# A change to a kernel

A Trainium2 kernel in raw Bass. Each change is traced through the code before it is run; then its result is given, and at the end why.

## The inputs

The reference program's inputs, by name, type and shape:

~~~text
x: float32 [8, 256, 512]
ctx_512: float32 [8, 256, 128]
L0_attn_W_qkv: float32 [512, 4096]
L0_attn_W_z: float32 [512, 2048]
L0_attn_W_b: float32 [512, 16]
L0_attn_W_a: float32 [512, 16]
L0_attn_conv_w: float32 [4096, 4]
L0_attn_dt_bias: float32 [16]
L0_attn_A_log: float32 [16]
L0_attn_norm_weight: float32 [128]
L0_attn_W_out: float32 [2048, 512]
L0_xattn_Wc: float32 [512, 512]
L0_xattn_bc: float32 [512]
L0_ffn_w_gate: float32 [2048, 512]
L0_ffn_w_up: float32 [2048, 512]
L0_ffn_w_down: float32 [512, 2048]
~~~

## The kernel

This version passes the check below. Parts that the changes do not touch are left out, as marked.

~~~python
from contextlib import ExitStack
import concourse.bass as bass
from concourse import mybir
F32 = mybir.dt.float32
F32R = mybir.dt.float32r
F16 = mybir.dt.float16
BF16 = mybir.dt.bfloat16
F8 = mybir.dt.float8e4
I32 = mybir.dt.int32
ALU = mybir.AluOpType
ACT = mybir.ActivationFunctionType
AX_X = mybir.AxisListType.X
P = 128
# ... lines 14 to 16 left out
HK, HV, DK = 8, 16, 128
PAIRS = B // 2
STEPS = HK * PAIRS
W_COLS = 6 * P
TAPS = 4
LEVELS = 6
H = P // 2
HALVES = (slice(0, H), slice(H, P))
# ... lines 25 to 27 left out
def bcast(ap, dim, n):
    u = ap.unsqueeze(dim)
    shape = list(u.shape)
    shape[dim] = n
    return u.to_broadcast(shape)
# ... lines 33 to 39 left out
def prepare(nc, ctx, ident, neg_half, x, W_b, W_a, conv_w, dt_bias, A_log, norm_weight):
    sh = Shared()
    def keep(name, shape, dt):
        return ctx.enter_context(nc.sbuf_tensor(name, shape, dt))
    sh.ident, sh.neg_half = ident, neg_half
    sh.ident16 = keep("ident16", [P, P], F16)
    sh.ones = keep("ones", [P, P], F32)
    sh.mask_ge = keep("mask_ge", [P, P], F32)
    sh.mask_gt = keep("mask_gt", [P, P], F32)
    sh.mask_lt = keep("mask_lt", [P, P], F32)
    sh.ones_r = keep("ones_r", [P, P], F32R)
    sh.mask_lt_r = keep("mask_lt_r", [P, P], F32R)
    sh.join_mask = keep("join_mask", [P, LEVELS, H], F16)
    sh.xn_hi = keep("xn_hi", [P, KT, B * T], F32R)
    sh.xn_lo = keep("xn_lo", [P, KT, B * T], F32R)
    sh.conv_half = keep("conv_half", [P, 4 * HK, TAPS], F32)
    sh.norm_half = keep("norm_half", [P, 1], F32)
    sh.gates = keep("gates", [P, 2 * (STEPS + 1), 16], F32)
    with ExitStack() as st:
        def sb(name, shape, dt):
            return st.enter_context(nc.sbuf_tensor(name, shape, dt))
        def ps(name, shape, dt):
            return st.enter_context(nc.psum_tensor(name, shape, dt))
        def sem(name):
            return st.enter_context(nc.semaphore(name))
# ... lines 65 to 102 left out
        R = TT // 2
        BEFORE = 2
        with nc.Block() as block:
# ... lines 106 to 123 left out
            def _(pool):
# ... lines 125 to 169 left out
                pool.wait_ge(const, 5 + 2 * (LEVELS + 1))
                pool.tensor_copy(sh.ident16[:, :], blocks[:, 0, :]).then_inc(const, 1)
                made = 6 + 2 * (LEVELS + 1)
                for rows in HALVES:
                    pool.wait_ge(const, made)
                    pool.tensor_tensor(sh.join_mask[rows, :, :], blocks[rows, 0:LEVELS, rows], blocks[rows, 1:LEVELS + 1, rows],
                                       ALU.subtract).then_inc(const, 1)
                    pool.wait_ge(const, made + 1)
                    pool.tensor_tensor(sh.join_mask[rows, :, :], sh.join_mask[rows, :, :],
                                       bcast(sh.ident16[rows, rows], 1, LEVELS), ALU.add).then_inc(const, 1)
                    made += 2
            @block.vector
            def _(dve):
# ... lines 183 to 227 left out
                dve.tensor_tensor(y[:, :, :], ps_ba[:, :, HV:], bcast(bias_row[:, :], 1, TT), ALU.add).then_inc(gate_dve, 1)
# ... lines 229 to 250 left out
                dve.tensor_tensor(g[:, :, :], y[:, :, :], bcast(e_alog[:, :], 1, TT), ALU.mult).then_inc(gate_dve, 1)
# ... lines 252 to 267 left out
            def _(pe):
# ... lines 269 to 283 left out
                pe.sem_inc(ba_ps, BEFORE)
# ... lines 285 to 304 left out
            def _(act):
                def copy_turned(i, odd):
                    for k in range(2):
# ... lines 308 to 310 left out
                        act.activation(xn_t[:, odd, k, :], ps_t[k][:, :], ACT.Copy).then_inc(xt_done, 1)
                def copy_gates(i, odd):
                    act.wait_ge(ba_ps, i + 1 + BEFORE)
                    act.activation(ba_t[:, bass.ds(2 * i, 2), :], ps_bat[odd][:, :, :], ACT.Copy).then_inc(ba_done, 1)
                act.sem_inc(ba_done, BEFORE)
# ... lines 316 to 324 left out
                act.activation(beta[:, :, :], ps_ba[:, :, 0:HV], ACT.Tanh, scale=0.5).then_inc(gate_act, 1)
# ... lines 326 to 328 left out
                act.activation(ya[:, :, :], ya[:, :, :], ACT.Exp, scale=-1.0).then_inc(gate_act, 1)
# ... lines 330 to 337 left out
def delta_rule(nc, sh, W_qkv, W_z, out_t):
    with ExitStack() as st:
        def sb(name, shape, dt):
            return st.enter_context(nc.sbuf_tensor(name, shape, dt))
        def ps(name, shape):
            return st.enter_context(nc.psum_tensor(name, shape, F32))
        def sem(name):
            return st.enter_context(nc.semaphore(name))
        N2 = 2 * T
        S = range(2)
# ... lines 348 to 350 left out
        FIRST = 1
# ... lines 352 to 357 left out
        qkv = sb("qkv", [P, 4, N2], F32)
        th = sb("th", [P, 2, N2], F32)
# ... lines 360 to 374 left out
        qk_off = [sb(f"qk_off{s}", [P, P], F32) for s in S]
        a_t = [sb(f"a_t{s}", [P, 4, P], F32) for s in S]
        ia_t = [sb(f"ia_t{s}", [P, 4, P], F32) for s in S]
# ... lines 378 to 383 stand in the diff
        i_less_r = [sb(f"i_less_r{s}", [P, 4, H], F16) for s in S]
        squared = [sb(f"squared{s}", [P, 4, P], F32) for s in S]
        inv_r = [sb(f"inv_r{s}", [P, 4, P], F32R) for s in S]
# ... lines 387 to 394 left out
        o_ss = [sb(f"o_ss{s}", [P, 4], F32) for s in S]
# ... lines 396 to 398 left out
        bank_a = [ps(f"bank_a{s}", [P, 4, P]) for s in S]
        bank_b = [ps(f"bank_b{s}", [P, 4, P]) for s in S]
        bank_c = [ps(f"bank_c{s}", [P, 4, P]) for s in S]
        w_in = [sem(f"w_in{i}") for i in range(RAW)]
        w_hi_done, w_lo_done = sem("w_hi_done"), sem("w_lo_done")
        proj_ps = sem("proj_ps")
        proj_ev = sem("proj_ev")
        conv = sem("conv")
# ... lines 407 to 413 stand in the diff
            return bank[:, 2 * which:2 * which + 2, :].rearrange("p a (h c) -> p (a h) c", h=2)
        kk_ps, qk_ps, d_ps, mask_done = two("kk_ps"), two("qk_ps"), two("d_ps"), two("mask_done")
        kk_done, qk_done, kk_off_done, qk_off_done = two("kk_done"), two("qk_done"), two("kk_off_done"), two("qk_off_done")
        decay_done, a_done, half_done, ia_done = two("decay_done"), two("a_done"), two("half_done"), two("ia_done")
        low_done, quarter_go, attn_done = two("low_done"), sem("quarter_go"), two("attn_done")
        v_ps, v_done, x0_done, t0_ps = two("v_ps"), two("v_done"), two("x0_done"), two("t0_ps")
        r_ps, r_done, x_ps, x_done, t_done = two("r_ps"), two("r_done"), two("x_ps"), two("x_done"), two("t_done")
# ... lines 421 to 423 left out
        o_ps, o0_done, o1_done, oss_done, ovar = two("o_ps"), two("o0_done"), two("o1_done"), two("oss_done"), two("ovar")
        opow, on_done, ot_ps, out_done, out_dma = two("opow"), two("on_done"), two("ot_ps"), two("out_done"), two("out_dma")
        with nc.Block() as zero:
            @zero.sync
            def _(sp):
# ... lines 429 to 431 left out
                for s in S:
                    sp.sem_inc(out_dma[s], 16 * FIRST)
            @zero.tensor
            def _(pe):
                pe.sem_inc(ss_ps, FIRST)
            @zero.scalar
            def _(act):
                for s in S:
                    act.sem_inc(o0_done[s], FIRST)
                act.sem_inc(proj_ev, BANKS)
                act.sem_inc(z_th_done, FIRST)
            @zero.gpsimd
            def _(pool):
# ... lines 445 to 448 left out
                for s in S:
                    pool.memset(o[s][:, :, :], 0.0)
                    pool.memset(inv_r[s][:, :, :].bitcast(F32), 0.0)
                pool.sem_inc(len_done, FIRST)
            @zero.vector
            def _(dve):
                dve.memset(conv_in[:, :, :, :], 0.0)
                for z in (z_raw, z_th):
# ... lines 457 to 462 stand in the diff
                    dve.sem_inc(done, FIRST)
        with nc.Block() as block:
            @block.sync
            def _(sp):
# ... lines 467 to 492 left out
                for s in S:
                    sp.wait_ge(out_dma[s], 16 * (STEPS + 2 + FIRST))
            @block.tensor
            def _(pe):
                def blocks(s):
                    return slice(T * s, T * s + P), slice(T * s + P, T * s + T), slice(T * s, T * s + T)
                def project(n, g, p, first, last):
                    tok = bass.ds(N2 * p, N2)
                    for part in range(first, last):
# ... lines 502 to 508 left out
                        pe.matmul(out, w_hi[:, k, cols], sh.xn_lo[:, k, tok], start=False, stop=False)
                        product = pe.matmul(out, w_hi[:, k, cols], sh.xn_hi[:, k, tok], start=False, stop=(k == KT - 1))
                        if k == KT - 1:
# ... lines 512 to 518 stand in the diff
                        pe.matmul(bank_b[s][:, :, :], sh.mask_lt_r[:, :], g_mask[s][:, 0, :, :], start=False,
                                  stop=True).then_inc(d_ps[s], 1)
                def key_scores(n, made):
# ... lines 522 to 527 stand in the diff
                        pe.matmul(bank_a[s][:, 2, :], k[:, b1], k[:, b1], start=True, stop=True).then_inc(kk_ps[s], 1)
                def query_scores(n):
# ... lines 530 to 535 stand in the diff
                def values(n):
                    pe.wait_ge(silu_done, 3 * n + 1)
                    for s in S:
                        pe.wait_ge(qk_off_done[s], n + 1)
                        for hb in range(4):
                            k, e = hb // 2, hb % 2
# ... lines 542 to 557 stand in the diff
                        if l == 0:
                            pe.wait_ge(o1_done[s], n + FIRST)
                        if l == LEVELS - 1:
                            pe.wait_ge(low_done[s], n + 1)
                        pe.sem_inc(quarter_go, 1)
                        for hb in range(4):
                            if l == LEVELS - 1:
                                last = pe.matmul(folded(bank_c[s])[H:, hb, :], a_low[s][0:H, hb, :], inv[s][0:H, hb, :],
                                                 start=True, stop=True)
                            else:
                                for rows in HALVES:
                                    last = pe.matmul(folded(bank_c[s])[rows, hb, :], a_half[s][rows, hb, :],
                                                     inv[s][rows, hb, :], start=True, stop=True)
                        last.then_inc(r_ps[s], 1)
# ... lines 572 to 583 stand in the diff
                                for rows in HALVES:
                                    pe.matmul(folded(bank_a[s])[rows, hb, :], inv_t[s][rows, hb, :],
                                              i_less_r[s][rows, hb, :], start=True, stop=True)
                            for hb in range(4):
                                for rows in HALVES:
                                    last = pe.matmul(folded(bank_a[s], 1)[rows, hb, :], i_less_r[s][rows, hb, :],
                                                     inv_t[s][rows, hb, :], start=True, stop=True)
                        last.then_inc(x_ps[s], 1)
                def solve(n, k, s):
                    if k == 0:
                        pe.wait_ge(v_done[s], n + 1)
                        pe.wait_ge(x_done[s], 2 * n + 2)
                    else:
                        pe.wait_ge(o0_done[s], n + 1 + FIRST)
                        pe.wait_ge(vr_done[s], n + 1)
                    for e in range(2):
                        last = pe.matmul(bank_c[s][:, e, :], inv_r[s][:, 2 * k + e, :], v_r[s][:, e, :],
                                         start=True, stop=True)
                    last.then_inc(w_ps[s], 1)
                def residual(n, k, s, projects):
                    pe.wait_ge(w0_done[s], 2 * n + k + 1)
                    if k == 0:
                        pe.wait_ge(ia_done[s], n + 1)
                        pe.wait_ge(*((decay_done[s], n + 2) if projects else (out_done[s], n + 1)))
# ... lines 608 to 613 left out
                def correct(n, k, s):
                    pe.wait_ge(res_done[s], 2 * n + k + 1 + FIRST)
# ... lines 616 to 624 left out
                def outputs(n, k, s):
                    pe.wait_ge(w_done[s], 2 * n + k + 1)
                    for e in range(2):
                        last = pe.matmul(bank_c[s][:, e, :], attn_t[s][:, 2 * k + e, :], w[s][:, 2 * k + e, :],
                                         start=True, stop=True)
# ... lines 630 to 635 stand in the diff
                    last.then_inc(ss_ps, 1)
                def to_channels(n, behind_values):
                    for s in S:
# ... lines 639 to 645 left out
                def step(n, g, p):
                    projects = p is not None
                    def parts(first, last):
# ... lines 649 to 655 stand in the diff
                    parts(5, 7)
                    level_r(n, 1)
                    values(n)
                    level_x(n, 1)
                    parts(7, 8)
                    level_r(n, 2)
                    parts(8, 9)
# ... lines 663 to 667 left out
                    parts(11, 12)
                    level_r(n, 4)
                    parts(12, 14)
                    level_x(n, 4)
                    parts(14, 16)
                    level_r(n, 5)
# ... lines 674 to 711 stand in the diff
                step(STEPS, None, None)
                to_channels(STEPS + 1, False)
            @block.scalar
            def _(act):
                def tile_copy(n, j):
                    act.wait_ge(proj_ps, TILES * n + j + 1)
                    src = proj[j % BANKS][:, :]
                    if j < 4:
                        by_batch = src.rearrange("p (b t) -> p b t", b=2)
                        act.wait_ge(conv, CONVS * n + FIRST)
                        act.activation(conv_in[:, j, :, TAPS - 1:], by_batch, ACT.Copy)
                        act.wait_ge(*((qk_ps[1], n + 1) if j < 2 else (v_ps[1], n + 1)))
                        act.activation(qkv[:, j, :].rearrange("p (b t) -> p b t", b=2), by_batch, ACT.Copy,
                                       scale=taps[:, j, TAPS - 1:]).then_inc(proj_ev, 1)
                    else:
                        act.wait_ge(z_done, n + 1 + FIRST)
                        act.activation(z_raw[:, j - 4, :], src, ACT.Copy).then_inc(proj_ev, 1)
# ... lines 729 to 742 stand in the diff
                        if used is not None:
                            act.wait_ge(attn_done[s], used)
                        act.activation(decay[s][:, :, :], bank_b[s][:, :, :], ACT.Exp).then_inc(decay_done[s], 1)
                def key_off(n, used):
                    for s in S:
                        act.wait_ge(kk_done[s], n + 1)
# ... lines 749 to 759 stand in the diff
                        act.wait_ge(v_ps[s], n + 1)
                        act.activation(v_r[s][:, :, :], bank_b[s][:, 0:2, :], ACT.Copy, scale=k_len[:, 2 * s:2 * s + 1])
                        act.activation(v[s][:, 0:2, :], bank_b[s][:, 0:2, :], ACT.Copy, scale=k_len[:, 2 * s:2 * s + 1])
                        act.activation(v[s][:, 2:4, :], bank_b[s][:, 2:4, :], ACT.Copy,
                                       scale=k_len[:, 2 * s + 1:2 * s + 2]).then_inc(v_done[s], 1)
                def step(n, project, next_g):
                    act.wait_ge(conv, CONVS * n + FIRST)
                    act.wait_ge(ss_ps, n + FIRST)
                    act.activation(th[:, :, :], qkv[:, 2:4, :], ACT.Tanh).then_inc(th_done, 1)
# ... lines 769 to 812 stand in the diff
                            act.activation(w[s][:, 2 * k:2 * k + 2, :], bank_c[s][:, 0:2, :],
                                           ACT.Copy).then_inc(w0_done[s], 1)
                    w_copy(0)
                    if project:
                        tile_copy(n, 3)
                        if next_g is not None:
                            split(next_g, 3)
                        tile_copy(n, 4)
                    for s in S:
                        act.wait_ge(o_ps[s], 2 * n + 1)
                        act.activation(o[s][:, 0:2, :], bank_c[s][:, 0:2, :], ACT.Copy).then_inc(o0_done[s], 1)
                    for s in S:
                        act.wait_ge(v2_done[s], n + 1)
                        act.activation(v_r[s][:, :, :], v[s][:, 2:4, :], ACT.Copy).then_inc(vr_done[s], 1)
                    for s in S:
                        for e in range(2):
                            last = act.activation(o_off[s][:, e, :], bank_b[s][:, 2 + e, :], ACT.Copy,
                                                  scale=gate_off[:, s, e:e + 1])
                        last.then_inc(off_done[s], 1)
                    w_copy(1)
                    if project:
                        key_off(n + 1, n + 1)
# ... lines 835 to 855 stand in the diff
                    at = 2 * k + j if j < 2 else CONVS // 4 * j + k
                    out = qkv[:, j, :].rearrange("p (b t) -> p b t", b=2)
                    if k == 0:
                        dve.wait_ge(proj_ev, TILES * n + j + 1 + BANKS)
                    else:
                        dve.wait_ge(conv, CONVS * n + (at - 1 if j < 2 else at) + FIRST)
                    dve.scalar_tensor_tensor(out=out, in0=conv_in[:, j, :, k:k + T], scalar=taps[:, j, k:k + 1], in1=out,
                                             op0=ALU.mult, op1=ALU.add).then_inc(conv, 1)
                def silu(n, i):
                    tiles, places = (slice(2, 4), slice(0, 2)) if i == 0 else (slice(i - 1, i), slice(i - 1, i))
                    dve.wait_ge(th_done, 2 * n + (1 if i == 0 else 2))
                    dve.scalar_tensor_tensor(out=qkv[:, tiles, :], in0=th[:, places, :], scalar=1.0, in1=qkv[:, tiles, :],
                                             op0=ALU.add, op1=ALU.mult).then_inc(silu_done, 1)
# ... lines 869 to 873 left out
                def variances(n):
                    for s in S:
                        dve.wait_ge(oss_done[s], n + 1)
# ... lines 877 to 880 left out
                def gated(n):
                    dve.wait_ge(z_done, n + FIRST)
                    for s in S:
                        dve.wait_ge(ot_ps[s], n + 1)
                        dve.wait_ge(out_dma[s], 16 * (n + FIRST))
# ... lines 886 to 888 left out
                def z_gate(n):
                    dve.wait_ge(z_th_done, n + FIRST)
# ... lines 891 to 894 left out
                def key_gate(n):
                    dve.wait_ge(ss_ps, n + FIRST)
                    dve.tensor_scalar(sumsq[:, :], bank_a[0][:, 3, 0:8], EPS, None, ALU.add).then_inc(ss_done, 1)
                    dve.wait_ge(ss_done, n)
                    dve.reciprocal(k_inv[:, :], sumsq[:, 4:8]).then_inc(inv_done, 1)
                    dve.wait_ge(inv_done, n)
                    dve.tensor_tensor(gate[:, :, :].rearrange("p s (k e) -> p s k e", k=2),
                                      sh.gates[:, bass.ds(2 * n, 2), 0:4].rearrange("p s (k e) -> p s k e", k=2),
                                      bcast(k_inv[:, :].rearrange("p (s k) -> p s k", k=2), 3, 2),
                                      ALU.mult).then_inc(gate_done, 1)
                def off_gate(n):
# ... lines 906 to 908 left out
                    dve.tensor_tensor(gate_off[:, :, 2:4], sh.gates[:, bass.ds(2 * n, 2), 6:8],
                                      bcast(k_inv[:, :].rearrange("p (s k) -> p s k", k=2)[:, :, 0], 2, 2),
                                      ALU.mult).then_inc(gate_done, 1)
                    for s in S:
                        dve.wait_ge(ovar[s], n)
                    dve.tensor_copy(q_eps_last[:, :], q_eps[:, :]).then_inc(eps_done, 1)
                    dve.wait_ge(eps_done, 2 * n - 1)
                    dve.tensor_scalar(q_eps[:, :], sumsq[:, 0:4], float(DK) * EPS, None, ALU.mult).then_inc(eps_done, 1)
                def key_diagonal(n, s):
                    dve.wait_ge(kk_ps[s], n + 1)
                    dve.tensor_tensor(kk_diag[s][:, :, :], bank_a[s][:, 0:3:2, :], bcast(sh.mask_gt[:, :], 1, 2),
                                      ALU.mult).then_inc(kk_done[s], 1)
                def matrix(n, s, used):
                    dve.wait_ge(kk_done[s], n + 1)
                    dve.wait_ge(decay_done[s], n + 1)
                    if used is not None:
                        dve.wait_ge(gate_done, 2 * used - 1)
                        dve.wait_ge(ia_done[s], used)
                        dve.wait_ge(low_done[s], used)
                    for hb in range(4):
                        last = dve.scalar_tensor_tensor(out=a_t[s][:, hb, :], in0=decay[s][:, hb, :],
# ... lines 930 to 935 stand in the diff
                                                 bcast(sh.ident[rows, rows], 1, 4), ALU.add)
                    last.then_inc(half_done[s], 1)
                    dve.wait_ge(half_done[s], n + 1)
# ... lines 939 to 944 stand in the diff
                                          ALU.mult).then_inc(qk_done[s], 1)
                    silu(n, 0)
                    def attention(s):
                        dve.wait_ge(qk_done[s], n + 1)
                        for hb in range(4):
                            last = dve.scalar_tensor_tensor(out=attn_t[s][:, hb, :], in0=decay[s][:, hb, :],
                                                            scalar=gate[:, s, hb:hb + 1], in1=qk_diag[s][:, hb // 2, :],
                                                            op0=ALU.mult, op1=ALU.mult)
                        last.then_inc(attn_done[s], 1)
                    def taps_of(*which):
                        if project:
                            for j, k in which:
                                tap(n, j, k)
                    for l in range(LEVELS):
                        for s in S:
                            dve.wait_ge(r_ps[s], LEVELS * n + l + 1)
# ... lines 961 to 963 left out
                            else:
                                dve.tensor_tensor(i_less_r[s][:, :, :], folded(bank_c[s]),
                                                  bcast(sh.join_mask[:, l + 1, :], 1, 4), ALU.mult).then_inc(r_done[s], 1)
# ... lines 967 to 972 left out
                        if l == 2:
                            taps_of((1, 0), (0, 1))
                        if l == 3:
                            taps_of((1, 1), (0, 2), (1, 2))
                        if l == 4:
                            gated(n)
                            if project:
                                silu(n, 1)
# ... lines 981 to 987 stand in the diff
                        for s in S:
                            dve.wait_ge(aw_ps[s], 2 * n + k + 1)
                            dve.tensor_tensor(resid[s][:, 0:2, :], v[s][:, 2 * k:2 * k + 2, :], bank_b[s][:, 0:2, :],
                                              ALU.subtract).then_inc(res_done[s], 1)
                    def add_correction(k, s):
# ... lines 993 to 1003 stand in the diff
                        add_correction(0, s)
                        dve.wait_ge(w_done[s], 2 * n + 1)
                        for e in range(2):
                            last = dve.tensor_scalar(w_decayed[s][:, e, :], w[s][:, e, :], gate_off[:, s, 2 + e:3 + e], None,
# ... lines 1008 to 1016 stand in the diff
                            last = dve.scalar_tensor_tensor(out=v[s][:, 2 + e, :], in0=bank_b[s][:, e, :],
# ... lines 1018 to 1040 stand in the diff
                for j in range(TILES):
                    split(j, j + 1)
# ... lines 1043 to 1048 stand in the diff
                    dve.tensor_copy(taps[:, 0:2, :], by_kind[:, :, bass.ds(g, 1), :].rearrange("p a h j -> p a (h j)"))
                    dve.tensor_copy(taps[:, 2:4, :], sh.conv_half[:, bass.ds(2 * HK + 2 * g, 2), :])
                    dve.drain()
# ... lines 1052 to 1055 left out
                for s in S:
                    dve.wait_ge(ovar[s], STEPS + 1)
                dve.wait_ge(eps_done, 2 * STEPS)
                dve.tensor_copy(q_eps_last[:, :], q_eps[:, :]).then_inc(eps_done, 1)
                dve.wait_ge(eps_done, 2 * STEPS + 1)
# ... lines 1061 to 1063 left out
            def _(pool):
                def normalise(n):
                    for s in S:
                        pool.wait_ge(ovar[s], n + 1)
                        pool.tensor_tensor(o_scale[s][:, :], o_var[s][:, :], sh.neg_half[:, 0:4], ALU.pow).then_inc(opow[s], 1)
                    for s in S:
# ... lines 1070 to 1081 stand in the diff
                        if used is not None:
                            pool.wait_ge(aw_ps[s], used)
                        pool.tensor_tensor(ia_t[s][:, :, :], a_t[s][:, :, :], bcast(sh.ident[:, :], 1, 4),
                                           ALU.add).then_inc(ia_done[s], 1)
# ... lines 1086 to 1100 stand in the diff
                        step(PAIRS * g + p, True)
                step(STEPS, False)
                normalise(STEPS + 1)
        clear_semaphores(nc, w_in[0], out_dma[1])
def attend(nc, ident, neg_half, x, ctx_in, out_t, W_out, Wc, bc, w_gate, w_up, w_down, x2_dram, xq_dram, wq_dram):
    HEADS, GROUPS, HD = 16, 4, 32
# ... lines 1107 to 1117 left out
    with ExitStack() as st:
        def sb(name, shape, dt):
            return st.enter_context(nc.sbuf_tensor(name, shape, dt))
        def sem(name):
            return st.enter_context(nc.semaphore(name))
        def two(name):
            return [sem(f"{name}{u}") for u in U]
# ... lines 1125 to 1178 left out
        wo_in = [sem(f"wo_in{i}") for i in range(4)]
        wo_hi_done, wo_lo_done = sem("wo_hi_done"), sem("wo_lo_done")
        wc_in, wc_ps, wc_t_done, wc_hi_done, wc_done = (sem("wc_in"), sem("wc_ps"), sem("wc_t_done"), sem("wc_hi_done"),
                                                        sem("wc_done"))
        k_zero, ctx_k_in, ctx_v_in, rep_done, k_ps, k_done = (sem("k_zero"), sem("ctx_k_in"), sem("ctx_v_in"),
                                                              sem("rep_done"), sem("k_ps"), sem("k_done"))
        o_in, o_hi_done, o_lo_done, o_used = two("o_in"), two("o_hi_done"), two("o_lo_done"), sem("o_used")
# ... lines 1186 to 1197 left out
        wq_in, wq_dma = [sem(f"wq_in{i}") for i in range(RAW)], two("wq_dma")
        wq_blocks, wq_scaled, wq_steps, wq_round, wq_done = (sem("wq_blocks"), sem("wq_scaled"), sem("wq_steps"),
                                                             sem("wq_round"), sem("wq_done"))
# ... lines 1201 to 1205 left out
        with nc.Block() as block:
            @block.sync
            def _(sp):
# ... lines 1209 to 1226 left out
                def load_chunk(b, i):
# ... lines 1228 to 1230 left out
                    if i < 4:
                        rows = (w_gate, w_up)[i // 2].rearrange("(n p) d -> n p d", p=P)
# ... lines 1233 to 1326 left out
            def _(pe):
                PIECES = 4 * KE // 2
                def project(b, first, last):
# ... lines 1330 to 1351 left out
                def keys(b, half):
# ... lines 1353 to 1357 left out
                    for i in range(2):
                        for k in range(2):
                            rows = k_rep[:, k, 2 * half + i, :, :].rearrange("p j d -> p (j d)")
# ... lines 1361 to 1459 left out
            def _(act):
# ... lines 1461 to 1476 left out
                def keys(b, half):
# ... lines 1478 to 1480 left out
                    for j in range(PER):
                        rows = slice(HD * j, HD * j + HD)
# ... lines 1483 to 1766 left out
            def _(pool):
                pool.memset(k_blocks[:, :, :, :], 0.0).then_inc(k_zero, 1)
                def scale(b, u):
# ... lines 1770 to 1849 left out
def feed_forward(nc, ident_f32, x2_dram, xq_dram, wq_dram, out):
    I = 4 * D
# ... lines 1852 to 1859 left out
    with ExitStack() as st:
        def sb(name, shape, dt):
            return st.enter_context(nc.sbuf_tensor(name, shape, dt))
        def sem(name):
            return st.enter_context(nc.semaphore(name))
# ... lines 1865 to 1892 left out
        g_ps, silu_done, in_done = sem("g_ps"), sem("gsilu_done"), sem("in_done")
        i_blocks, i8_done, iq_done = sem("i_blocks"), [two(f"i8_done{u}") for u in U], sem("iq_done")
        iq_ps, iqt_done = two("iq_ps"), two("iqt_done")
        d_ps, y_done = sem("dn_ps"), sem("y_done")
# ... lines 1897 to 2167 left out
~~~

## The check

Each version is built for the chip and then run in the instruction-level simulator with its race detector on. The run must end, and the outputs must be finite and agree with the reference within bounds. A version can fail by a data race, a semaphore race, a deadlock, NaN or inf, wrong values, a read of memory that it has not written, or a refusal by the build. The simulator fills memory that was never written with NaN and refuses most reads of bytes that still belong to an earlier tile. The race detector takes semaphore waits and drains, with what follows from them, as order. Queue order serves between TensorE's matmuls and transposes, except in the row-tile case below; on another engine it does not order a compute instruction's write after an earlier compute instruction's read, whatever the distance. It also counts as data races, when nothing orders them, two engines on one PSUM bank and 32-partition quadrant, reads included; two matmuls from different row tiles of one tiling mode into one bank and quadrant; and two Pool instructions in which different Q7 cores both read or both write the same 16 partitions, the cores being counted from each operand's start partition. A wait on an engine's compute instruction covers its earlier compute instructions. Most reads of SBUF or PSUM bytes last written under another tensor's name are refused, padding included.

## Change 1, to the kernel above

~~~diff
--- before.py
+++ after.py
@@ -378,6 +378,7 @@
         attn_t = [sb(f"attn_t{s}", [P, 4, P], F32) for s in S]
         a_half = [sb(f"a_half{s}", [P, 4, H], F16) for s in S]
         a_low = [sb(f"a_low{s}", [P, 4, H], F16) for s in S]
+        g_cols = sb("g_cols", [P, 2, 8], F32)
         g_mask = [sb(f"g_mask{s}", [P, 2, 4, P], F32R) for s in S]
         inverse = [sb(f"inverse{s}", [P, 2, 4, H], F16) for s in S]
         inv, inv_t = ([inverse[s][:, which, :, :] for s in S] for which in range(2))
@@ -407,7 +408,7 @@
         th_done, silu_done = sem("th_done"), sem("silu_done")
         sq_done, ss_ps, ss_done, len_done = sem("sq_done"), sem("ss_ps"), sem("ss_done"), sem("len_done")
         z_th_done, z_done = sem("z_th_done"), sem("z_done")
-        inv_done, gate_done, eps_done = sem("inv_done"), sem("gate_done"), sem("eps_done")
+        inv_done, gate_done, eps_done, cols_done = sem("inv_done"), sem("gate_done"), sem("eps_done"), sem("cols_done")
         def two(name):
             return [sem(f"{name}{s}") for s in S]
         def folded(bank, which=0):
@@ -457,6 +458,7 @@
                     dve.memset(z[:, :, :], 0.0)
                 dve.memset(gate[:, :, :], 0.0)
                 dve.memset(gate_off[:, :, :], 0.0)
+                dve.memset(g_cols[:, :, :], 0.0)
                 dve.memset(q_eps[:, :], 1.0)
                 dve.memset(q_eps_last[:, :], 1.0)
                 for done in (conv, z_done, *o1_done, *res_done):
@@ -512,7 +514,7 @@
                             product.then_inc(proj_ps, 1)
                 def decay_sums(n, free):
                     for s in S:
-                        pe.wait_ge(mask_done[s], 2 * n + 2)
+                        pe.wait_ge(mask_done[s], n + 1)
                         if free is not None:
                             pe.wait_ge(out_done[s], free)
                         pe.matmul(bank_b[s][:, :, :], sh.mask_lt_r[:, :], g_mask[s][:, 1, :, :], start=True, stop=False)
@@ -522,6 +524,8 @@
                     if made is not None:
                         pe.wait_ge(silu_done, made)
                     for s in S:
+                        if made is not None:
+                            pe.wait_ge(x_done[s], 2 * n)
                         b0, b1, both = blocks(s)
                         k = qkv[:, 1, :]
                         pe.matmul(bank_a[s][:, 0:2, :], k[:, b0], k[:, both], start=True, stop=True)
@@ -530,6 +534,7 @@
                     for s in S:
                         b0, b1, both = blocks(s)
                         pe.wait_ge(res_done[s], 2 * n + FIRST)
+                        pe.wait_ge(decay_done[s], n + 1)
                         pe.matmul(bank_b[s][:, 0:2, :], qkv[:, 1, b0], qkv[:, 0, both], start=True, stop=True)
                         pe.matmul(bank_b[s][:, 2, :], qkv[:, 1, b1], qkv[:, 0, b1], start=True,
                                   stop=True).then_inc(qk_ps[s], 1)
@@ -542,16 +547,15 @@
                             at = T * s + P * k
                             last = pe.transpose(bank_b[s][:, hb, :], qkv[:, 2 + e, at:at + P], sh.ident[:, :])
                         last.then_inc(v_ps[s], 1)
-                def first_inverse(n):
-                    for s in S:
-                        pe.wait_ge(x0_done[s], n + 1)
-                        pe.wait_ge(kk_off_done[s], n + 1)
-                        pe.sem_inc(quarter_go, 1)
-                        for hb in range(4):
-                            for rows in HALVES:
-                                last = pe.transpose(bank_a[s][rows, 0, :].bitcast(F16)[:, H * hb:H * hb + H],
-                                                    inv_t[s][rows, hb, :], sh.ident16[rows, rows])
-                        last.then_inc(t0_ps[s], 1)
+                def first_inverse(n, s):
+                    pe.wait_ge(x0_done[s], n + 1)
+                    pe.wait_ge(kk_off_done[s], n + 1)
+                    pe.sem_inc(quarter_go, 1)
+                    for hb in range(4):
+                        for rows in HALVES:
+                            last = pe.transpose(bank_a[s][rows, 0, :].bitcast(F16)[:, H * hb:H * hb + H],
+                                                inv_t[s][rows, hb, :], sh.ident16[rows, rows])
+                    last.then_inc(t0_ps[s], 1)
                 def level_r(n, l):
                     for s in S:
                         pe.wait_ge(t_done[s], LEVELS * n + l + 1)
@@ -572,12 +576,20 @@
                 def level_x(n, l):
                     for s in S:
                         pe.wait_ge(r_done[s], LEVELS * n + l + 1)
-                        if l == LEVELS - 1:
-                            pe.wait_ge(x_done[s], 2 * n + 1)
                         pe.sem_inc(quarter_go, 1)
                         if l == LEVELS - 1:
                             for hb in range(4):
-                                last = pe.matmul(folded(bank_a[s], 1)[0:H, hb, :], i_less_r[s][H:, hb, :], inv_t[s][H:, hb, :],
+                                last = pe.matmul(folded(bank_c[s])[0:H, hb, :], i_less_r[s][H:, hb, :], inv[s][H:, hb, :],
+                                                 start=True, stop=True)
+                        elif l == LEVELS - 2:
+                            up, low = HALVES
+                            for hb in range(4):
+                                pe.matmul(folded(bank_a[s])[up, hb, :], inv_t[s][up, hb, :], i_less_r[s][up, hb, :],
+                                          start=True, stop=True)
+                                pe.matmul(folded(bank_a[s])[low, hb, :], i_less_r[s][low, hb, :], inv_t[s][low, hb, :],
+                                          start=True, stop=True)
+                            for hb in range(4):
+                                last = pe.matmul(folded(bank_a[s], 1)[up, hb, :], i_less_r[s][up, hb, :], inv_t[s][up, hb, :],
                                                  start=True, stop=True)
                         else:
                             for hb in range(4):
@@ -630,6 +642,7 @@
                     last.then_inc(o_ps[s], 1)
                 def sums_of_squares(n):
                     pe.wait_ge(sq_done, n + 1)
+                    pe.wait_ge(x_done[0], 2 * n + 1)
                     for c in range(8):
                         last = pe.matmul(bank_a[0][:, 3, c:c + 1], th[:, c // 4, P * (c % 4):P * (c % 4) + P], sh.ones[:, 0:1],
                                          start=True, stop=True)
@@ -649,7 +662,11 @@
                         if projects:
                             project(n, g, p, first, last)
                     query_scores(n)
-                    parts(0, 4)
+                    parts(0, 2)
+                    first_inverse(n, 0)
+                    parts(2, 3)
+                    first_inverse(n, 1)
+                    parts(3, 4)
                     level_r(n, 0)
                     parts(4, 5)
                     level_x(n, 0)
@@ -674,38 +691,36 @@
                     if projects:
                         decay_sums(n + 1, n + 1)
                     level_x(n, 5)
-                    parts(16, 18)
-                    for s in S:
-                        solve(n, 0, s)
+                    parts(16, 17)
                     if projects:
                         sums_of_squares(n)
-                        key_scores(n + 1, 3 * n + 3)
+                    for s in S:
+                        solve(n, 0, s)
+                    parts(17, 18)
                     for s in S:
                         residual(n, 0, s, projects)
                     parts(18, 19)
                     for s in S:
                         correct(n, 0, s)
-                    parts(19, 20)
+                    if projects:
+                        key_scores(n + 1, 3 * n + 3)
                     for s in S:
                         outputs(n, 0, s)
                         between(n, s)
+                    parts(19, 20)
+                    for s in S:
+                        solve(n, 1, s)
                     parts(20, 21)
                     for s in S:
-                        solve(n, 1, s)
-                    parts(21, 22)
-                    for s in S:
                         residual(n, 1, s, projects)
-                    parts(22, 23)
+                    parts(21, 23)
                     for s in S:
                         correct(n, 1, s)
                     parts(23, 24)
                     for s in S:
                         outputs(n, 1, s)
-                    if projects:
-                        first_inverse(n + 1)
                 decay_sums(0, None)
                 key_scores(0, None)
-                first_inverse(0)
                 with pe.Fori(0, HK) as g:
                     with pe.Fori(0, PAIRS) as p:
                         step(PAIRS * g + p, g, p)
@@ -729,14 +744,22 @@
                 def split(g, j):
                     act.wait_ge(w_in[j % RAW], 16 * (TILES // RAW * g + j // RAW + 1))
                     act.activation(w_hi[:, :, P * j:P * j + P], w_raw[j % RAW][:, :, :], ACT.Copy).then_inc(w_hi_done, 1)
-                def squares(n):
-                    for s in S:
-                        act.wait_ge(o0_done[s], n + FIRST)
-                        act.wait_ge(o1_done[s], n + FIRST)
+                def squares(n, s):
+                    act.wait_ge(o0_done[s], n + FIRST)
+                    act.wait_ge(o1_done[s], n + FIRST)
+                    for hb in range(4):
+                        last = act.activation(squared[s][:, hb, :], o[s][:, hb, :], ACT.Square,
+                                              accum_out=o_ss[s][:, hb:hb + 1])
+                    last.then_inc(oss_done[s], 1)
+                def mask_gates(n, s, copied):
+                    if copied is not None:
+                        act.wait_ge(cols_done, copied)
+                        act.wait_ge(d_ps[s], copied)
+                    for i in range(2):
                         for hb in range(4):
-                            last = act.activation(squared[s][:, hb, :], o[s][:, hb, :], ACT.Square,
-                                                  accum_out=o_ss[s][:, hb:hb + 1])
-                        last.then_inc(oss_done[s], 1)
+                            last = act.activation(g_mask[s][:, i, hb, :], sh.mask_ge[:, :], ACT.Copy,
+                                                  scale=g_cols[:, s, 4 * i + hb:4 * i + hb + 1])
+                    last.then_inc(mask_done[s], 1)
                 def decays(n, used):
                     for s in S:
                         act.wait_ge(d_ps[s], n + 1)
@@ -749,11 +772,10 @@
                         if used is not None:
                             act.wait_ge(yz_ps[s], used)
                         act.activation(kk_off[s][:, :], bank_a[s][:, 1, :], ACT.Copy).then_inc(kk_off_done[s], 1)
-                def inverse_turned(n):
-                    for s in S:
-                        act.wait_ge(t0_ps[s], n + 1)
-                        act.activation(inv[s].rearrange("p h c -> p (h c)"),
-                                       bank_a[s][:, 0, :].bitcast(F16), ACT.Copy).then_inc(t_done[s], 1)
+                def inverse_turned(n, s):
+                    act.wait_ge(t0_ps[s], n + 1)
+                    act.activation(inv[s].rearrange("p h c -> p (h c)"),
+                                   bank_a[s][:, 0, :].bitcast(F16), ACT.Copy).then_inc(t_done[s], 1)
                 def value_copies(n):
                     act.wait_ge(len_done, n + FIRST)
                     for s in S:
@@ -769,44 +791,51 @@
                     for s in S:
                         act.wait_ge(qk_done[s], n + 1)
                         act.activation(qk_off[s][:, :], bank_b[s][:, 1, :], ACT.Copy).then_inc(qk_off_done[s], 1)
-                    squares(n)
+                    for s in S:
+                        inverse_turned(n, s)
+                        squares(n, s)
                     if project:
                         tile_copy(n, 0)
                     for l in range(LEVELS):
+                        if project and l == LEVELS - 1:
+                            decays(n + 1, n + 1)
                         for s in S:
                             act.wait_ge(x_ps[s], LEVELS * n + l + 1)
-                            x = folded(bank_a[s], 1)
                             if l < LEVELS - 2:
                                 act.activation(inverse[s][:, :, :, :].rearrange("p w h c -> p (w h c)"),
                                                bank_a[s][:, :, :].rearrange("p a c -> p (a c)"),
                                                ACT.Copy).then_inc(t_done[s], 1)
                             elif l == LEVELS - 2:
                                 act.activation(inv[s], folded(bank_a[s]), ACT.Copy).then_inc(t_done[s], 1)
-                                act.activation(inv_t[s][H:, :, :], x[H:, :, :], ACT.Copy)
-                                for rows in HALVES:
-                                    last = act.activation(inv_r[s][rows, :, rows], x[rows, :, :], ACT.Copy)
-                                last.then_inc(x_done[s], 1)
                             else:
-                                act.activation(inv_r[s][0:H, :, H:], x[0:H, :, :], ACT.Copy).then_inc(x_done[s], 1)
+                                act.activation(inv_r[s][0:H, :, H:], folded(bank_c[s])[0:H, :, :],
+                                               ACT.Copy).then_inc(x_done[s], 1)
                         if l == 0:
                             for s in S:
                                 act.wait_ge(a_done[s], n + 1)
                                 act.activation(a_low[s][0:H, :, :], a_t[s][0:H, :, H:], ACT.Copy).then_inc(low_done[s], 1)
                         if l == 1:
                             value_copies(n)
+                        if l == LEVELS - 2:
+                            for s in S:
+                                act.activation(inv_r[s][0:H, :, 0:H], folded(bank_a[s], 1)[0:H, :, :], ACT.Copy)
+                                act.activation(inv_r[s][H:, :, H:], folded(bank_a[s])[H:, :, :],
+                                               ACT.Copy).then_inc(x_done[s], 1)
                         if project:
                             if l in (1, 3):
                                 tile_copy(n, 1 + l // 2)
+                            if l == 2:
+                                for s in S:
+                                    mask_gates(n + 1, s, n + 1)
                             if l == 3:
                                 act.wait_ge(conv, CONVS * n + CONVS // 2 + FIRST)
                                 act.wait_ge(silu_done, 3 * n + 1)
                                 act.activation(th[:, :, :], qkv[:, 0:2, :], ACT.Tanh).then_inc(th_done, 1)
+                            if l == LEVELS - 2:
+                                act.wait_ge(silu_done, 3 * n + 3)
+                                act.activation(th[:, :, :], qkv[:, 0:2, :], ACT.Square).then_inc(sq_done, 1)
                             if next_g is not None and l in (0, 1, 5):
                                 split(next_g, l if l < 2 else 2)
-                    if project:
-                        decays(n + 1, n + 1)
-                        act.wait_ge(silu_done, 3 * n + 3)
-                        act.activation(th[:, :, :], qkv[:, 0:2, :], ACT.Square).then_inc(sq_done, 1)
                     def w_copy(k):
                         for s in S:
                             act.wait_ge(w_ps[s], 4 * n + 2 * k + 1)
@@ -835,21 +864,22 @@
                         tile_copy(n, 5)
                         act.wait_ge(proj_ev, TILES * n + TILES + BANKS)
                         act.activation(z_th[:, :, :], z_raw[:, :, :], ACT.Tanh, scale=0.5).then_inc(z_th_done, 1)
-                        inverse_turned(n + 1)
                     if next_g is not None:
                         for j in (4, 5):
                             split(next_g, j)
                 for j in range(TILES):
                     split(0, j)
+                for s in S:
+                    mask_gates(0, s, None)
                 decays(0, None)
                 key_off(0, None)
-                inverse_turned(0)
                 with act.Fori(0, HK) as g:
                     with act.Fori(0, PAIRS - 1) as p:
                         step(PAIRS * g + p, True, None)
                     step(PAIRS * g + PAIRS - 1, True, g + 1)
                 step(STEPS, False, None)
-                squares(STEPS + 1)
+                for s in S:
+                    squares(STEPS + 1, s)
             @block.vector
             def _(dve):
                 def tap(n, j, k):
@@ -930,6 +960,7 @@
                                                         scalar=gate[:, s, hb:hb + 1], in1=kk_diag[s][:, hb // 2, :],
                                                         op0=ALU.mult, op1=ALU.mult)
                     last.then_inc(a_done[s], 1)
+                def first_factors(n, s):
                     dve.wait_ge(a_done[s], n + 1)
                     for rows in HALVES:
                         last = dve.tensor_tensor(a_half[s][rows, :, :], a_t[s][rows, :, rows],
@@ -939,6 +970,9 @@
                     dve.tensor_tensor(inv_t[s], a_half[s][:, :, :], bcast(sh.join_mask[:, 0, :], 1, 4),
                                       ALU.mult).then_inc(x0_done[s], 1)
                 def step(n, project, next_g):
+                    if project:
+                        dve.wait_ge(mask_done[1], n + 1)
+                        dve.tensor_copy(g_cols[:, :, :], sh.gates[:, bass.ds(2 * n + 2, 2), 8:16]).then_inc(cols_done, 1)
                     for s in S:
                         dve.wait_ge(qk_ps[s], n + 1)
                         dve.tensor_tensor(qk_diag[s][:, :, :], bank_b[s][:, 0:3:2, :], bcast(sh.mask_ge[:, :], 1, 2),
@@ -981,7 +1015,7 @@
                                 silu(n, 2)
                         if l == 5:
                             z_gate(n)
-                            taps_of((2, 0))
+                            taps_of((2, 0), (2, 1))
                         if next_g is not None and l in (2, 3):
                             split(l - 2, TILES * next_g + l - 1)
                     def take_residual(k):
@@ -993,11 +1027,8 @@
                         dve.wait_ge(w_ps[s], 4 * n + 2 * k + 2)
                         wk = w[s][:, 2 * k:2 * k + 2, :]
                         dve.tensor_tensor(wk, wk, bank_c[s][:, 0:2, :], ALU.add).then_inc(w_done[s], 1)
-                    if project:
-                        for s in S:
-                            key_diagonal(n + 1, s)
                     take_residual(0)
-                    taps_of((2, 1))
+                    taps_of((2, 2))
                     if next_g is not None:
                         split(2, TILES * next_g + 3)
                     for s in S:
@@ -1008,9 +1039,9 @@
                                                      ALU.mult)
                         last.then_inc(wd_done[s], 1)
                     if project:
+                        for s in S:
+                            key_diagonal(n + 1, s)
                         key_gate(n + 1)
-                        taps_of((2, 2))
-                        matrix(n + 1, 0, n + 1)
                     for s in S:
                         dve.wait_ge(yz_ps[s], n + 1)
                         for e in range(2):
@@ -1018,23 +1049,28 @@
                                                             scalar=gate_off[:, s, e:e + 1], in1=v[s][:, 2 + e, :],
                                                             op0=ALU.mult, op1=ALU.add)
                         last.then_inc(v2_done[s], 1)
+                    if project:
+                        matrix(n + 1, 0, n + 1)
                     taps_of((3, 0))
                     if next_g is not None:
                         split(3, TILES * next_g + 4)
+                    take_residual(1)
+                    if project:
+                        first_factors(n + 1, 0)
+                    for s in S:
+                        add_correction(1, s)
+                    taps_of((3, 1))
                     if project:
                         matrix(n + 1, 1, n + 1)
-                    take_residual(1)
-                    taps_of((3, 1))
-                    for s in S:
-                        add_correction(1, s)
-                    taps_of((3, 2))
-                    if project:
                         off_gate(n + 1)
                     for s in S:
                         dve.wait_ge(o_ps[s], 2 * n + 2)
                         dve.wait_ge(off_done[s], n + 1)
                         dve.tensor_tensor(o[s][:, 2:4, :], bank_c[s][:, 0:2, :], o_off[s][:, :, :],
                                           ALU.subtract).then_inc(o1_done[s], 1)
+                    if project:
+                        first_factors(n + 1, 1)
+                    taps_of((3, 2))
                     if next_g is not None:
                         for j in (4, 5):
                             split(j, TILES * next_g + j + 1)
@@ -1043,6 +1079,7 @@
                 for s in S:
                     key_diagonal(0, s)
                     matrix(0, s, None)
+                    first_factors(0, s)
                 with dve.Fori(0, HK) as g:
                     dve.wait_ge(conv, CONVS * PAIRS * g + FIRST)
                     by_kind = sh.conv_half[:, 0:2 * HK, :].rearrange("p (a h) j -> p a h j", a=2)
@@ -1070,12 +1107,6 @@
                         pool.wait_ge(opow[s], n + 1)
                         pool.tensor_tensor(o[s][:, :, :], o[s][:, :, :], bcast(o_scale[s][:, :], 2, P),
                                            ALU.mult).then_inc(on_done[s], 1)
-                def mask_gates(n):
-                    for s in S:
-                        for i in range(2):
-                            g_cols = sh.gates[:, bass.ds(2 * n + s, 1), 8 + 4 * i:12 + 4 * i].rearrange("p a h -> p (a h)")
-                            pool.tensor_tensor(g_mask[s][:, i, :, :], bcast(sh.mask_ge[:, :], 1, 4), bcast(g_cols, 2, P),
-                                               ALU.mult).then_inc(mask_done[s], 1)
                 def with_identity(n, used):
                     for s in S:
                         pool.wait_ge(a_done[s], n + 1)
@@ -1086,15 +1117,11 @@
                 def step(n, project):
                     normalise(n)
                     if project:
-                        for s in S:
-                            pool.wait_ge(d_ps[s], n + 1)
-                        mask_gates(n + 1)
                         pool.wait_ge(ss_done, n + 1)
                         for s in S:
                             pool.wait_ge(v_done[s], n + 1)
                         pool.tensor_tensor(k_len[:, :], sumsq[:, 4:8], pos_half[:, :], ALU.pow).then_inc(len_done, 1)
                         with_identity(n + 1, 2 * n + 2)
-                mask_gates(0)
                 with_identity(0, None)
                 with pool.Fori(0, HK) as g:
                     with pool.Fori(0, PAIRS) as p:
~~~

### Trace

1. Hunks in order.
- `g_cols` [P,2,8] F32 (64 bytes a partition) and semaphore `cols_done` appear; `g_cols` is zeroed in the first block.
- `decay_sums` waits `mask_done[s]` n+1 instead of 2n+2. `key_scores` gains `x_done[s]` 2n, `query_scores` gains `decay_done[s]` n+1.
- `first_inverse` becomes per s and moves into step n, after `query_scores`.
- `level_x`: level 5 writes `folded(bank_c[s])[0:H]`; level 4 drops one product and swaps operands on the low half.
- `sums_of_squares` waits `x_done[0]` 2n+1 and moves before `solve`; `key_scores` moves after `correct(n,0,s)`; the parts are regrouped.
- ACT: `mask_gates` arrives from Pool, `inverse_turned` moves to the step's start, `decays` moves to level 5, the squaring of `th` to level 4, and the `inv_r` copies change.
- DVE: `first_factors` is split from `matrix`, `g_cols` is copied, and `key_diagonal`, `matrix` and taps are reordered.
- Pool loses `mask_gates` and its `d_ps` waits.

2. `g_cols`. Step n on DVE waits `mask_done[1]` n+1, then writes from gates rows 2n+2 and 2n+3, columns 8:16; `cols_done` reaches n+1. ACT calls `mask_gates(n+1, s, n+1)` and waits `cols_done` n+1 and `d_ps[s]` n+1. At n=0: `mask_gates(0)` makes `mask_done` 1, DVE passes, `cols_done`=1, ACT passes, `mask_done`=2, and `decay_sums(1)` waits 2. At the last projecting step n=STEPS-1 the rows are 2·STEPS and 2·STEPS+1, inside 2(STEPS+1). `mask_done[1]` also covers the s=0 reads, issued earlier on ACT. `d_ps` covers the matmuls that read the old `g_mask`. Column 4i+hb matches the old 8+4i+hb.

3. Does step 0 need real gates instead of zeros? Step 0 has no projection before it: `matrix(0, ...)` multiplies by the zeroed `gate`, since `key_gate` is first called for n+1=1, and `attention` uses the same `gate`. Decays for step 0 are exp(0)=1, finite. Step 0 yields zeros either way.

4. Level 4 and 5 algebra. `matmul` gives lhsT.T @ rhs. `a_low` holds A21 transposed, so `level_r` 5 makes A21·inv11 on rows H:. The old X used `inv_t[H:]`, that is inv22 transposed. The new one reads `inv[s][H:]`. At level 4 the low product is `i_less_r[low]`.T @ `inv_t[low]`, the transposed result, and ACT copies all of `folded(bank_a[s])` into `inv`: up = inv11, low = inv22 transposed. `level_r` 5 reads only `inv[0:H]`, the untransposed half. `inv_r[0:H,:,0:H]` comes from `folded(bank_a[s],1)` and `inv_r[H:,:,H:]` from the low half, both transposed. All three blocks agree with the old ones.

5. Bank c at level 5. R goes to partitions 64-127 from row tile 0, X to 0-63 from row tile 64. X waits `r_done` 6n+6, after the DVE read. ACT reads 0:H and raises `x_done` to 2n+2; `solve(n,0,s)` waits `x_done[s]` 2n+2 before it overwrites `bank_c`. Within level 5, R and X do not meet in a quadrant. Operand halves match: `i_less_r[H:]` with `inv[H:]`.

6. `x_done` counts. Level 4 raises each s once (2n+1), after the late `inv_r` copies; level 5 once (2n+2). `t_done` rises before the `inv_r` copies. Can PE overwrite `bank_a` between? `level_r` 5 and `level_x` 5 use `bank_c`; `decay_sums` uses `bank_b`; the next writers are `sums_of_squares`, waiting `x_done[0]` 2n+1, and `key_scores(n+1)`, waiting 2(n+1). Closed.

7. `inv_r` written at level 4 against `correct(n-1,1,s)`, its last reader: ACT waited `t0_ps[s]` n+1 in `inverse_turned(n, s)`, raised by a later PE instruction. `inv` rewritten by `inverse_turned(n)` against `level_x` 5 of n-1: `t0_ps[s]` n+1 is a later PE instruction. `inv_t` rewritten in `first_factors(n+1)`: `r_ps` of level 5, waited by DVE, is later than `level_x` 4, its last reader.

8. Do DVE and ACT read `bank_a[0]` together? `key_gate(n+1)` reads plane 3 after `key_diagonal`, while `key_off` on ACT needs only `kk_done` and `yz_ps` directly. Reads against reads collide, as the Trainium skill's PSUM page states. But ACT has already executed `act.wait_ge(v2_done[s], n + 1)` before `w_copy(1)` and `key_off`, and DVE issues the v2 operations after `key_gate`. Ordered. In the prologue there is no `key_gate`.

9. PE against `key_gate`: `key_scores` for both s ended at `kk_ps[1]` n+2, which DVE waited. The next writer is `first_inverse(n+1,0)`, waiting `x0_done[0]` n+2, later on DVE than `key_gate`, and `kk_off_done`. For s=1 the same pair of waits applies.

10. Bank b. `query_scores(0)` would meet `decays(0)`; `decay_done[s]` 1 orders it. `decay_sums(n+1)` waits `out_done` n+1; ACT reads at level 5; `residual(n,0)` waits `decay_done` n+2. v2 reads by DVE and `o_off` reads by ACT are separated by `v2_done` for both s.

11. Deadlock, ACT at level 4: it waits `silu_done` 3n+3. DVE gives this at its own level 4, after `r_ps` level 4, `th_done` 2n+2 (ACT level 3) and `ot_ps`. `to_channels` in the step sits in lines left out, but `decay_sums` already needs `out_done`, so it precedes that point; nothing in it is shown waiting for ACT level 5. ACT at level 5 first waits `d_ps` n+2; PE reaches it through `mask_done` n+2 (ACT level 2) and `out_done`, both earlier. No cycle.

12. Deadlock at the step's start and end. `first_inverse(n,1)` waits `x0_done[1]` n+1, produced on DVE after `o_ps[1]` 2n, already issued by PE. ACT `tile_copy(n,4)` needs part 19; PE runs parts(19,20) before `solve(n,1)`, which needs `o0_done` behind that copy. `outputs(n,0)` needs `w_done`, which does not depend on tile 4. `tile_copy(n,0)` follows both `inverse_turned` calls and `parts(3,4)` follows both transposes. In step STEPS the transposes still run; `x0_done` STEPS+1 came from step STEPS-1. `quarter_go` totals per run are unchanged.

13. Same-engine hazards on DVE. `kk_diag` is rewritten after `a_done` was waited in `first_factors`. `gate` is rewritten in `key_gate(n+1)` after `attention(n)` read it: `decays` waited `attn_done` n+1, `residual` waited `decay_done`, DVE waited `aw_ps`. `k_inv` is rewritten after `off_gate` reads, covered by its `eps_done` wait. `gate_off` against ACT's `o_off`: `add_correction(1)` waits for a `correct` behind `w0_done`, later than those reads.

14. Taps: with three per tile, (2,0),(2,1) at level 5 are 6 and 7, then (2,2)=8, (3,0..2)=9..11. The order is kept; `proj_ev` for tile 2 comes from ACT level 3.

15. `th`: squaring at level 4 follows `silu_done` 3n+3, which covers both silu reads; the next tanh waits `ss_ps`. Pool no longer waits `d_ps`, but only `mask_gates` needed it; `normalise` and `with_identity` keep their own waits. `cols_done` lies between `w_in[0]` and `out_dma[1]` in creation order, so it falls in the cleared range.

16. Weighing: no fault was found. The riskiest access is `key_gate`'s read of `bank_a[0]` beside `key_off`'s, closed by `act.wait_ge(v2_done[s], n + 1)`; next is the late `inv_r` copy, closed by `pe.wait_ge(x_done[0], 2 * n + 1)` for s=0 and by `key_scores`' `pe.wait_ge(x_done[s], 2 * n)` for s=1. Some residual risk lies in the lines left out. The forecast is a pass.

Verdict before the run: it passes the check (chance of passing: 82 in 100).

### Result

The version passed the check. It also gave the right result on a Trainium2 chip.

## Why change 1 passed

A near version failed with a data race:

~~~text
PsumBankConflict: PSUM bank conflict (core 0): PE WRITE(bank_b0) and the earlier Activation READ(bank_b0) both use PSUM bank 4, partitions 0-31, and nothing orders them: the earlier instruction is Activation instruction #54 and engine PE is only synchronized with Activation instructions through #53.
Prior Instruction I-2029 : ACT Activation wait:S[d_ps0]>=1 out=[dt.float32@decay0_set:[[512, 128], [1, 512]]] in=[dt.float32@bank_b0_set:[[512, 128], [1, 512]], 0, 1, 0] func=ActivationFunctionType.Exp  update:S[decay_done0]++1
[cut]
~~~

From that version to this one:

~~~diff
--- before.py
+++ after.py
@@ -535,4 +535,5 @@
                         b0, b1, both = blocks(s)
                         pe.wait_ge(res_done[s], 2 * n + FIRST)
+                        pe.wait_ge(decay_done[s], n + 1)
                         pe.matmul(bank_b[s][:, 0:2, :], qkv[:, 1, b0], qkv[:, 0, both], start=True, stop=True)
                         pe.matmul(bank_b[s][:, 2, :], qkv[:, 1, b1], qkv[:, 0, b1], start=True,
~~~

The easiest place to break was PSUM `bank_b` on the first trip. `decays(0, None)` on ACT reads all of `bank_b[s]`, and `query_scores(0)` on PE overwrites planes 0 to 2. Its wait `pe.wait_ge(res_done[s], 2 * n + FIRST)` asks for 1 there, which the first block's increments already supply.

Before the change, `first_inverse(0)` ran ahead of the loop. Its `pe.wait_ge(kk_off_done[s], n + 1)` put PE behind `key_off`, which ACT issues after `decays(0, None)`. The change moves `first_inverse` behind `query_scores`, so that cover goes. The added `pe.wait_ge(decay_done[s], n + 1)` replaces it.

The near version lacks only that line. Its message names the pair: PE's write of `bank_b0` and the ACT `Exp` that waits `S[d_ps0]>=1` and raises `decay_done0`. On later trips `residual` of the step before already waited `(decay_done[s], n + 2)`, so the line decides only trip 0.

The deciding rule, from the check and the message, is that two engines on one PSUM bank and quadrant need an order, reads included. The Trainium skill's PSUM page calls such an overlap a hardware error. The near version on a chip: not run.

The trace in hindsight. Step 10 decided it: `decay_done[s]` 1 orders `query_scores(0)` behind `decays(0)`. It did not say that `first_inverse(0)` gave that order before, and step 16 ranked `key_gate` as riskiest instead. Step 11 rested on left-out lines for `to_channels`, step 14 on the unprinted value of `CONVS`, and step 15 guessed the range that `clear_semaphores` clears. The pass settles for the simulator that no deadlock, race or wrong value came from these; the right result on the chip supports the values there.

To carry over. When a block that waits on another engine is moved later in a queue, list what its waits ordered for the instructions now ahead of it, first trip included, where a pre-incremented semaphore such as `res_done` holds nothing back.
